# A change to a kernel

A Trainium2 kernel in raw Bass. Each change is traced through the code before it is run; then its result is given, and at the end why.

## The inputs

From the reference program:

~~~python
kernel_name = 'mk_adj_preln_d1_adj_r2_df2ebb'
_drawn_inputs = setup_inputs
def setup_inputs(seed: int=0):
    np.random.seed(seed)
    _w = jnp.asarray
    def _rec_inputs():
        import jax
        import jax.numpy as jnp
        _gk = jax.random.key(seed)
        x = -0.0001538 + 1 * jax.random.normal(jax.random.fold_in(_gk, 1), (32, 256, 384), jnp.float32)
        _a = jax.random.bernoulli(jax.random.fold_in(_gk, 2), 0.0625, (32, 256, 256))
        _a = jnp.logical_or(_a, jnp.eye(256, dtype=bool))
        adj = _a
        return (x, adj)
    x, adj = _rec_inputs()
    def _L0_gnn_setup():
        import jax, jax.numpy as jnp
        import numpy as np
        B, S, H = (4, 1024, 384)
        NUM_HEADS = 6
        HEAD_SIZE = H // NUM_HEADS
        NEG = -9000000000000000.0
        def _heads(x):
            b, s, _ = x.shape
            return x.reshape(b, s, NUM_HEADS, HEAD_SIZE).transpose(0, 2, 1, 3)
        key = jax.random.key(seed)
        ks = jax.random.split(key, 10)
        seq_inputs = jax.random.normal(ks[0], (B, S, H), dtype=jnp.float32)
        gm = jax.random.randint(ks[1], (B, S, S), 0, 2) > 0
        graph_mask = gm | jnp.eye(S, dtype=bool)[None]
        sc = 1.0 / np.sqrt(H)
        Wq = jax.random.normal(ks[2], (H, H), dtype=jnp.float32) * sc
        bq = jnp.zeros((H,), dtype=jnp.float32)
        Wk = jax.random.normal(ks[3], (H, H), dtype=jnp.float32) * sc
        bk = jnp.zeros((H,), dtype=jnp.float32)
        Wv = jax.random.normal(ks[4], (H, H), dtype=jnp.float32) * sc
        bv = jnp.zeros((H,), dtype=jnp.float32)
        Wf = jax.random.normal(ks[5], (H, H), dtype=jnp.float32) * sc
        bf = jnp.zeros((H,), dtype=jnp.float32)
        return {'seq_inputs': seq_inputs, 'Wq': Wq, 'bq': bq, 'Wk': Wk, 'bk': bk, 'Wv': Wv, 'bv': bv, 'Wf': Wf, 'bf': bf, 'graph_mask': graph_mask}
    _L0_gnn_all = _L0_gnn_setup()
    _L0_gnn_in = {k: v for k, v in _L0_gnn_all.items() if k in ('Wq', 'bq', 'Wk', 'bk', 'Wv', 'bv', 'Wf', 'bf')}
    del _L0_gnn_all
    return {'x': x, 'adj': adj, 'L0_gnn_Wq': _L0_gnn_in['Wq'], 'L0_gnn_bq': _L0_gnn_in['bq'], 'L0_gnn_Wk': _L0_gnn_in['Wk'], 'L0_gnn_bk': _L0_gnn_in['bk'], 'L0_gnn_Wv': _L0_gnn_in['Wv'], 'L0_gnn_bv': _L0_gnn_in['bv'], 'L0_gnn_Wf': _L0_gnn_in['Wf'], 'L0_gnn_bf': _L0_gnn_in['bf']}
def setup_inputs(seed=0):
    import zlib
    import numpy as np
    out = dict(_drawn_inputs(seed))
    spreads = {'L0_gnn_bq': (0.0, 0.8),
     'L0_gnn_bk': (0.0, 0.8),
     'L0_gnn_bv': (0.0, 0.1),
     'L0_gnn_bf': (0.0, 0.1)}
    factors = {}
    for name, (base, spread) in spreads.items():
        noise = np.random.default_rng([zlib.crc32(name.encode()), seed]).standard_normal(out[name].shape)
        drawn = base * np.exp(spread * noise) if base else spread * noise
        out[name] = jnp.asarray(drawn.astype(out[name].dtype))
    for name, factor in factors.items():
        out[name] = (out[name] * factor).astype(out[name].dtype)
    return out
~~~

## The kernel

This version passes the check below. Parts that the changes do not touch are left out, as marked.

~~~python
import math
from contextlib import ExitStack
import concourse.bass as bass
from concourse import mybir
F32 = mybir.dt.float32
F16 = mybir.dt.float16
I32 = mybir.dt.int32
ALU = mybir.AluOpType
ACT = mybir.ActivationFunctionType
AX_X = mybir.AxisListType.X
P = 128
HEADS = 6
EPS = 1e-5
NEG = -9000000000000000.0
H_SCALE = 2.0 ** 10
P_SCALE = 2.0 ** 14
P_RAISE = math.log(P_SCALE)
TOP = 2.0 ** 14
LEAST = 2.0 ** -60
LEAST_QK = 2.0 ** -10
W_COL = (0, 1, 4)
EXPONENT = 0x7F800000
WARM_UPS = 22
WARM_UPS_MORE = 14
FAR = 3.0e38
RING = 4
def gnn_attention(nc, x, adj, Wq, bq, Wk, bk, Wv, bv, Wf, bf, out):
    B, S, H = x.shape
    D = H // HEADS
    C = H // P
    QT = S // P
    V1 = D + 1
    UNITS = QT * C
    GROUPS = UNITS // 2
    LAG = 4
    assert D * 2 == P and QT == 2 and C == 3 and B % 2 == 0
    ctx = ExitStack()
    with ctx:
        def sb(name, shape, dt):
            return ctx.enter_context(nc.sbuf_tensor(name, shape, dt))
        def bank(name):
            return ctx.enter_context(nc.psum_tensor(name, [P, 512], F32))
        def sem(name):
            return ctx.enter_context(nc.semaphore(name))
        w_raw = sb("w_raw", [P, 4, C, H], F32)
        w_hi = sb("w_hi", [P, 4, C, H], F16)
        w_lo = sb("w_lo", [P, 4, C, H], F16)
# ... lines 48 to 55 left out
        ident = sb("ident", [P, P], F32)
# ... lines 57 to 70 left out
        out_unscale = sb("out_unscale", [P, 1], F32)
        x_in = [sb(f"x_in{p}", [P, QT, H], F32) for p in range(RING)]
        adj_in = [sb(f"adj_in{p}", [P, QT, S], adj.dtype) for p in range(2)]
        residual = [sb(f"residual{p}", [P, QT, H], F32) for p in range(RING)]
# ... lines 75 to 80 left out
        normed = sb("normed", [P, QT, H], F32)
# ... lines 82 to 87 left out
        logits = [sb(f"logits{u}", [P, 2, S], F32) for u in range(3)]
        least = [sb(f"least{u}", [P, 2], F32) for u in range(3)]
        raised = [sb(f"raised{u}", [P, 2], F32) for u in range(3)]
        probs = [sb(f"probs{u}", [P, 2, S], F32) for u in range(3)]
        p_rows = [sb(f"p_rows{u}", [P, 2, 2, S], F16) for u in range(UNITS)]
        p_cols = [sb(f"p_cols{u}", [P, 2, 2, QT, P], F16) for u in range(UNITS)]
        inv_sum = [sb(f"inv_sum{t}", [P, HEADS], F32) for t in range(QT)]
        context = [sb(f"context{t}", [P, HEADS, D], F32) for t in range(QT)]
        ct_hi = [sb(f"ct_hi{t}", [P, C, P], F16) for t in range(QT)]
        ct_lo = [sb(f"ct_lo{t}", [P, C, P], F16) for t in range(QT)]
        result = [sb(f"result{t}", [P, H], F32) for t in range(QT)]
        score_bank = [bank("scores0"), bank("scores1")]
        peak_bank = bank("peaks")
        ctx_bank = bank("ctx")
        ring = [bank(f"ring{n}") for n in range(4)]
        R_HT = ring[0:2]
        R_QK = [ring[0], ring[3], ring[2]]
        R_V = [ring[3], ring[2]]
        R_CT = [ring[1], ring[0]]
        R_OUT = [ring[1], ring[3]]
        ctx_ps = ctx_bank[:, 0:HEADS * V1].rearrange("p (h d) -> p h d", h=HEADS)
        w_in = [sem(f"w_in{n}") for n in range(4)]
        small_in = sem("small_in")
        x_loaded = [sem(f"x_loaded{p}") for p in range(RING)]
        adj_loaded = [sem(f"adj_loaded{p}") for p in range(2)]
        p_placed = [sem(f"p_placed{u}") for u in range(UNITS)]
        out_stored = [sem(f"out_stored{t}") for t in range(QT)]
        dve_chain = sem("dve_chain")
        pool_const = sem("pool_const")
        peak_ready = sem("peak_ready")
        peaks_spread = sem("peaks_spread")
        peaks_joined = sem("peaks_joined")
        pool_chain = sem("pool_chain")
        scales_ready = sem("scales_ready")
        factors_ready = sem("factors_ready")
        wide_ready = sem("wide_ready")
# ... lines 124 to 134 left out
        residual_ready = sem("residual_ready")
        ht_ready = sem("ht_ready")
        h_hi_ready = sem("h_hi_ready")
        h_lo_ready = sem("h_lo_ready")
        qk_ready = sem("qk_ready")
        qk32_ready = sem("qk32_ready")
        qk_hi_ready = sem("qk_hi_ready")
        qk_lo_ready = sem("qk_lo_ready")
        v_ready = sem("v_ready")
        v_hi_ready = sem("v_hi_ready")
        v_lo_ready = sem("v_lo_ready")
        scores_ready = sem("scores_ready")
        logits_ready = sem("logits_ready")
        probs_ready = sem("probs_ready")
        raised_ready = sem("raised_ready")
        p_hi_ready = sem("p_hi_ready")
        p_lo_ready = sem("p_lo_ready")
        ctx_ready = sem("ctx_ready")
        inv_ready = sem("inv_ready")
        context_ready = sem("context_ready")
        ct_ready = sem("ct_ready")
        ct_hi_ready = sem("ct_hi_ready")
        ct_lo_ready = sem("ct_lo_ready")
        out_ready = sem("out_ready")
        result_ready = sem("result_ready")
        class Batch:
            def __init__(self, k):
                self.k, self.parity, self.slot = k, k % 2, k % RING
            def __add__(self, n):
                return Batch(self.k + n)
            def exists(self):
                return 0 <= self.k < B
            def count(self, per, extra=0):
                return self.k * per + extra
            def dma_count(self, buffers):
                return (self.k // buffers + 1) * 16
        def wait(eng, s, value):
            if value > 0:
                eng.wait_ge(s, value)
        def pair(j):
            return slice(j * P, (j + 1) * P)
        def w_scale(n):
            return f_scale[:, 0:1] if n == 3 else qkv_scale[:, W_COL[n]:W_COL[n] + 1]
        def cycles(cycle):
            for k in range(0, B + 2):
                cycle(Batch(k))
        x_v = x.rearrange("b (t p) h -> b p t h", p=P)
        adj_v = adj.rearrange("b (t p) k -> b p t k", p=P)
        out_v = out.rearrange("b (t p) h -> b t p h", p=P)
        block = ctx.enter_context(nc.Block())
        @block.sync
        def _(sp):
            def load_x(b):
                sp.dma_start(x_in[b.slot][:], x_v[b.k]).then_inc(x_loaded[b.slot], 16)
            def load_adj(b):
                sp.dma_start(adj_in[b.parity][:], adj_v[b.k]).then_inc(adj_loaded[b.parity], 16)
            def store(b, t):
                wait(sp, result_ready, b.count(2, t + 1))
                sp.dma_start(out_v[b.k, t], result[t][:]).then_inc(out_stored[t], 16)
            def transpose_probs(b, u):
                wait(sp, p_lo_ready, b.count(UNITS, u + 1))
                sp.dma_start_transpose(p_cols[u][:].rearrange("p w a s q -> p (w a s) q"),
                                       p_rows[u][:].rearrange("p w a k -> p (w a k)")).then_inc(p_placed[u], 16)
            def load_w(n, W):
                sp.dma_start(w_raw[:, n], W.rearrange("(c p) n -> p c n", p=P)).then_inc(w_in[n], 16)
            load_x(Batch(0))
            load_w(0, Wq)
            load_w(1, Wk)
            load_w(2, Wv)
            load_w(3, Wf)
            load_adj(Batch(0))
            for k in range(1, RING):
                load_x(Batch(k))
            load_adj(Batch(1))
            sp.wait_ge(mask_ready, 2)
            load_adj(Batch(2))
            def cycle(b):
                here, before, front = b.exists(), (b + -1).exists(), (b + 1).exists()
                if before:
                    transpose_probs(b + -1, 4)
                if (b + -2).exists():
                    store(b + -2, 0)
                if before:
                    transpose_probs(b + -1, 5)
                if here:
                    transpose_probs(b, 0)
                if (b + -2).exists():
                    store(b + -2, 1)
                if here and (b + 4).exists():
                    wait(sp, residual_ready, b.count(2, 2))
                    load_x(b + 4)
                if here:
                    transpose_probs(b, 1)
                if here:
                    transpose_probs(b, 2)
                if (b + 3).exists() and front:
                    wait(sp, mask_ready, (b + 1).count(2, 2))
                    load_adj(b + 3)
                if here:
                    transpose_probs(b, 3)
            cycles(cycle)
            for t in range(QT):
                sp.wait_ge(out_stored[t], 16 * (B + 1))
        @block.gpsimd
        def _(pool):
            def normalise(b):
                wait(pool, var_ready, b.count(2, 2))
                pool.tensor_tensor(rstd[:], var_s[:], half[:], ALU.pow).then_inc(rstd_ready, 1)
                pool.wait_ge(rstd_ready, b.count(1, 1))
                wait(pool, ht_ready, b.count(2, 0))
                for t in range(QT):
                    pool.tensor_scalar(normed[:, t], x_in[b.slot][:, t], neg_mean[:, t:t + 1],
                                       rstd[:, t:t + 1], ALU.add, ALU.mult).then_inc(norm_ready, 1)
            def make_mask(b):
                wait(pool, adj_loaded[b.parity], b.dma_count(2))
                wait(pool, logits_ready, (b + -1).count(2 * UNITS, 0))
                for t in range(QT):
                    pool.tensor_scalar(mask[b.parity][:, t], adj_in[b.parity][:, t], -1.0,
                                       mask_scale[:, 0:1], ALU.add, ALU.mult).then_inc(mask_ready, 1)
            def split_lo(b, j):
                wait(pool, qk_hi_ready, b.count(C, j + 1))
                pool.tensor_tensor(split[b.parity][j][:, 0:4:3, :], qk32[j][:], split[b.parity][j][:, 1:3, :],
                                   ALU.subtract).then_inc(qk_lo_ready, 1)
            def add_bias(b):
                wait(pool, x_loaded[b.slot], b.dma_count(RING))
                if (b + -RING).exists():
                    wait(pool, result_ready, (b + -RING).count(2, 2))
                for t in range(QT):
                    pool.tensor_tensor(residual[b.slot][:, t], x_in[b.slot][:, t], bf_full[:],
                                       ALU.add).then_inc(residual_ready, 1)
            def probs_lo(b, u):
                wait(pool, p_hi_ready, b.count(UNITS, u + 1))
                pool.tensor_tensor(p_rows[u][:, 1], probs[u % 3][:], p_rows[u][:, 0],
                                   ALU.subtract).then_inc(p_lo_ready, 1)
            pool.memset(ident[:], 0.0).then_inc(pool_const, 1)
            pool.memset(half[:], -0.5).then_inc(pool_const, 1)
            pool.memset(ones_row[:], 1.0).then_inc(pool_const, 1)
            pool.memset(p_raise[:], P_RAISE).then_inc(pool_const, 1)
            pool.wait_ge(pool_const, 4)
            pool.affine_select(out=ident[:], in_=ident[:], compare_op=ALU.not_equal, fill=1.0, base=0,
                               pattern=[[-1, P]], channel_multiplier=1).then_inc(pool_const, 1)
            normalise(Batch(0))
            def chained(count):
                pool.wait_ge(pool_chain, count)
            pool.wait_ge(small_in, 64)
            pool.wait_ge(scales_ready, 1)
            pool.tensor_tensor(qkv_ratio[:, 0:2], qkv_scale[:, 2:4], qkv_unscale[:, 0:2],
                               ALU.mult).then_inc(pool_chain, 1)
            pool.tensor_tensor(logit_product[:, 0:1], qkv_unscale[:, 2:3], qkv_unscale[:, 3:4],
                               ALU.mult).then_inc(pool_chain, 1)
            pool.tensor_tensor(logit_product[:, 1:2], qkv_scale[:, 2:3], qkv_scale[:, 3:4],
                               ALU.mult).then_inc(pool_chain, 1)
            for n in range(2):
                pool.tensor_scalar(qk_bias_s[:, n], qk_bias[:, n], qkv_scale[:, 2 + n:3 + n], None,
                                   ALU.mult).then_inc(factors_ready, 1)
            chained(3)
            pool.tensor_scalar(qkv_ratio[:, 0:2], qkv_ratio[:, 0:2], 1.0 / H_SCALE, None,
                               ALU.mult).then_inc(factors_ready, 1)
            pool.tensor_scalar(logit_unscale[:], logit_product[:, 0:1], -1.0 / D ** 0.5, None,
                               ALU.mult).then_inc(factors_ready, 1)
            pool.tensor_scalar(mask_scale[:], logit_product[:, 1:2], -NEG * D ** 0.5, None,
                               ALU.mult).then_inc(factors_ready, 1)
            pool.wait_ge(factors_ready, 5)
            make_mask(Batch(0))
# ... lines 299 to 304 left out
            def cycle(b):
                here, before, front = b.exists(), (b + -1).exists(), (b + 1).exists()
                if before:
                    probs_lo(b + -1, 5)
                if (b + 2).exists():
                    normalise(b + 2)
                if here:
                    probs_lo(b, 0)
                if front:
                    make_mask(b + 1)
                if here:
                    probs_lo(b, 1)
                if front:
                    split_lo(b + 1, 0)
                if here:
                    probs_lo(b, 2)
                if front:
                    split_lo(b + 1, 1)
                if here:
                    probs_lo(b, 3)
                if front:
                    add_bias(b + 1)
                if here:
                    probs_lo(b, 4)
                if front:
                    split_lo(b + 1, 2)
            cycles(cycle)
        @block.scalar
        def _(act):
            def exps(b, u):
                wait(act, p_lo_ready, b.count(UNITS, u - 2))
                wait(act, logits_ready, b.count(2 * UNITS, 2 * u + 2))
                act.activation(raised[u % 3][:], least[u % 3][:], ACT.Identity,
                               bias=p_raise[:, 0:1]).then_inc(raised_ready, 1)
                wait(act, raised_ready, b.count(UNITS, u + 1))
                for a in range(2):
                    act.activation(probs[u % 3][:, a], logits[u % 3][:, a], ACT.Exp,
                                   bias=raised[u % 3][:, a:a + 1], scale=-1.0).then_inc(probs_ready, 1)
            def probs_hi(b, u):
                wait(act, probs_ready, b.count(2 * UNITS, 2 * u + 2))
                act.activation(p_rows[u][:, 0], probs[u % 3][:], ACT.Copy).then_inc(p_hi_ready, 1)
            def h_hi_part(b):
                for n, (c0, c1, src) in enumerate(((0, 2, R_HT[0]), (2, 3, R_HT[1]))):
                    wait(act, ht_ready, b.count(2, n + 1))
                    act.activation(h_hi[b.parity][:, c0:c1].rearrange("p c s -> p (c s)"),
                                   src[:, 0:(c1 - c0) * S], ACT.Relu).then_inc(h_hi_ready, 1)
            def qk_full(b, j):
                wait(act, qk_ready, b.count(C, j + 1))
                for n in range(2):
                    act.activation(qk32[j][:, n], R_QK[j][:, n * S:(n + 1) * S], ACT.Identity,
                                   bias=qk_bias_s[:, n, j:j + 1], scale=qkv_ratio[:, n:n + 1])\
                       .then_inc(qk32_ready, 1)
            def v_hi_part(b, t):
                wait(act, v_ready, b.count(2, t + 1))
                act.activation(v_hi[b.parity][:, t, :, 0:D], R_V[t][:, 0:H].rearrange("p (h d) -> p h d", d=D),
                               ACT.Copy, scale=qkv_ratio[:, 2:3]).then_inc(v_hi_ready, 1)
            def context_hi(b, t):
                wait(act, ct_ready, b.count(2, t + 1))
                act.activation(ct_hi[t][:].rearrange("p c q -> p (c q)"), R_CT[t][:, 0:H],
                               ACT.Copy).then_inc(ct_hi_ready, 1)
            def weights_hi(n, cols=slice(0, H)):
                act.activation(w_hi[:, n, :, cols], w_raw[:, n, :, cols], ACT.Copy,
                               scale=w_scale(n)).then_inc(w_hi_ready, 1)
            def load_column(dst, src):
                act.dma_start(dst, src.rearrange("(c p) -> p c", p=P),
                              allow_slow_non_contiguous=True).then_inc(small_in, 16)
# ... lines 371 to 375 left out
            act.wait_ge(pool_const, 5)
            act.activation(bv_wide[:, 0], zeros[:], ACT.Exp).then_inc(table_loaded, 1)
            act.wait_ge(table_loaded, 1)
            h_hi_part(Batch(0))
# ... lines 380 to 386 left out
            for c in range(C):
                act.activation(bv_wide[:, c], zeros[:], ACT.Identity,
                               bias=bv_col[:, c:c + 1]).then_inc(wide_ready, 1)
            qk_full(Batch(0), 1)
            qk_full(Batch(0), 2)
            act.wait_ge(bias_ps_ready, 1)
            act.activation(bf_full[:], ctx_bank[:, 0:H], ACT.Copy).then_inc(bf_ready, 1)
            act.wait_ge(scales_ready, 2)
            weights_hi(2)
            def cycle(b):
                here, before, front = b.exists(), (b + -1).exists(), (b + 1).exists()
                if front:
                    h_hi_part(b + 1)
                if here:
                    exps(b, 0)
                    probs_hi(b, 0)
                if here:
                    if b.k != 0:
                        v_hi_part(b, 1)
                    exps(b, 1)
                    probs_hi(b, 1)
                if b.k == 0:
                    v_hi_part(b, 0)
                    v_hi_part(b, 1)
                if front:
                    qk_full(b + 1, 0)
                if before:
                    context_hi(b + -1, 0)
                if here:
                    exps(b, 2)
                    probs_hi(b, 2)
                if front:
                    qk_full(b + 1, 1)
                if here:
                    exps(b, 3)
                    probs_hi(b, 3)
                if front:
                    qk_full(b + 1, 2)
                if here:
                    exps(b, 4)
                    probs_hi(b, 4)
                if b.k == 0:
                    act.wait_ge(scales_ready, 3)
                    weights_hi(3)
                if before:
                    context_hi(b + -1, 1)
                if here:
                    exps(b, 5)
                    probs_hi(b, 5)
                if front:
                    v_hi_part(b + 1, 0)
            cycles(cycle)
        @block.vector
        def _(dve):
            chain = [0]
            def step(*instructions):
                for i in instructions:
                    i.then_inc(dve_chain, 1)
                chain[0] += len(instructions)
                dve.wait_ge(dve_chain, chain[0])
            def mask_and_max(b, u):
                t, j = u // C, u % C
                wait(dve, scores_ready, b.count(GROUPS, u // 2 + 1))
                if u == 0:
                    wait(dve, mask_ready, b.count(2, 2))
                wait(dve, probs_ready, b.count(2 * UNITS, 2 * u - 4))
                for a in range(2):
                    dve.tensor_tensor_reduce(
                        out=logits[u % 3][:, a], in0=score_bank[a][:, u % 2 * S:(u % 2 + 1) * S],
                        in1=mask[b.parity][:, t], scale=logit_unscale[:, 0:1], scalar=FAR,
                        op0=ALU.add, op1=ALU.min, accum_out=least[u % 3][:, a:a + 1]).then_inc(logits_ready, 1)
            def h_lo_part(b):
                for n, (c0, c1, src) in enumerate(((0, 2, R_HT[0]), (2, 3, R_HT[1]))):
                    wait(dve, h_hi_ready, b.count(2, n + 1))
                    dve.scalar_tensor_tensor(
                        out=h_lo[b.parity][:, c0:c1].rearrange("p c s -> p (c s)"), in0=src[:, 0:(c1 - c0) * S],
                        scalar=0.0, in1=h_hi[b.parity][:, c0:c1].rearrange("p c s -> p (c s)"),
                        op0=ALU.max, op1=ALU.subtract).then_inc(h_lo_ready, 1)
            def qk_hi_part(b, j):
                wait(dve, qk32_ready, b.count(2 * C, 2 * j + 2))
                dve.tensor_copy(split[b.parity][j][:, 1:3], qk32[j][:]).then_inc(qk_hi_ready, 1)
            def v_lo_part(b, t):
                wait(dve, v_hi_ready, b.count(2, t + 1))
                dve.scalar_tensor_tensor(
                    out=v_lo[b.parity][:, t], in0=R_V[t][:, 0:H].rearrange("p (h d) -> p h d", d=D),
                    scalar=qkv_ratio[:, 2:3], in1=v_hi[b.parity][:, t, :, 0:D],
                    op0=ALU.mult, op1=ALU.subtract).then_inc(v_lo_ready, 1)
            def divide(b, t):
                wait(dve, ctx_ready, b.count(UNITS, C * (t + 1)))
                dve.reciprocal(inv_sum[t][:], ctx_ps[:, :, D]).then_inc(inv_ready, 1)
                dve.wait_ge(inv_ready, b.count(2, t + 1))
                dve.tensor_tensor(context[t][:], ctx_ps[:, :, 0:D],
                                  inv_sum[t][:].unsqueeze(2).to_broadcast([P, HEADS, D]),
                                  ALU.mult).then_inc(context_ready, 1)
            def context_lo(b, t):
                wait(dve, ct_hi_ready, b.count(2, t + 1))
                dve.tensor_tensor(ct_lo[t][:].rearrange("p c q -> p (c q)"), R_CT[t][:, 0:H],
                                  ct_hi[t][:].rearrange("p c q -> p (c q)"),
                                  ALU.subtract).then_inc(ct_lo_ready, 1)
            def finish(b, t):
                wait(dve, out_ready, b.count(2, t + 1))
                wait(dve, residual_ready, b.count(2, t + 1))
                wait(dve, out_stored[t], b.count(16, 16))
                dve.scalar_tensor_tensor(out=result[t][:], in0=R_OUT[t][:, 0:H], scalar=out_unscale[:, 0:1],
                                         in1=residual[b.slot][:, t], op0=ALU.mult,
                                         op1=ALU.add).then_inc(result_ready, 1)
            def layer_stats(b, parts):
                if 0 in parts:
                    wait(dve, x_loaded[b.slot], b.dma_count(RING))
                for t in parts:
                    dve.bn_stats(out=stats[:, t], in_=x_in[b.slot][:, t]).then_inc(moments, 1)
                if 1 not in parts:
                    return
# ... lines 500 to 504 left out
                dve.tensor_scalar(var_s[:], mean_var[:, :, 1], EPS, H_SCALE ** -2, ALU.add,
                                  ALU.mult).then_inc(var_ready, 1)
                dve.tensor_scalar(neg_mean[:], mean_var[:, :, 0], -1.0, None,
                                  ALU.mult).then_inc(var_ready, 1)
            def weight_peak(n, out):
                dve.wait_ge(w_in[n], 16)
                dve.tensor_reduce(out, w_raw[:, n].rearrange("p c n -> p (c n)"), AX_X, ALU.max,
                                  apply_absolute_value=True).then_inc(peak_ready, 1)
            def powers(cols, bounds, scales, unscales, nth):
                step(dve.tensor_scalar(bounds[:, cols].bitcast(I32), bounds[:, cols].bitcast(I32), EXPONENT, None,
                                       ALU.bitwise_and))
                step(dve.tensor_scalar(unscales[:, cols], bounds[:, cols], 1.0 / TOP, None, ALU.mult))
                dve.reciprocal(scales[:, cols], unscales[:, cols]).then_inc(scales_ready, 1)
                dve.wait_ge(scales_ready, nth)
            def join_peaks(spread, cols, nth):
                dve.wait_ge(peaks_spread, nth)
                n = cols.stop - cols.start
                dve.tensor_reduce(peak_all[:, cols], spread[:, 0:n * P].rearrange("p (n q) -> p n q", n=n), AX_X,
                                  ALU.max).then_inc(peaks_joined, 1)
                dve.wait_ge(peaks_joined, nth)
            def weights_lo(n, nth, cols=slice(0, H)):
                dve.wait_ge(w_hi_ready, nth)
                dve.scalar_tensor_tensor(
                    out=w_lo[:, n, :, cols], in0=w_raw[:, n, :, cols], scalar=w_scale(n),
                    in1=w_hi[:, n, :, cols], op0=ALU.mult, op1=ALU.subtract).then_inc(w_lo_ready, 1)
            for t in range(QT):
                dve.sem_inc(out_stored[t], 16)
            step(dve.memset(zeros[:], 0.0))
            for p in range(2):
                dve.memset(v_hi[p][:, :, :, D:V1], 1.0).then_inc(ones_ready, 1)
            layer_stats(Batch(0), (0, 1))
            weight_peak(0, peak[:, 0:1])
# ... lines 537 to 563 left out
            def scale_output():
                join_peaks(ring[1], slice(5, 6), 3)
                step(dve.tensor_scalar(f_bound[:], peak_all[:, 5:6], LEAST, None, ALU.max))
                powers(slice(0, 1), f_bound, f_scale, f_unscale, 3)
                step(dve.tensor_tensor(out_unscale[:], qkv_unscale[:, 5:6], f_unscale[:], ALU.mult))
            def cycle(b):
                here, before, front = b.exists(), (b + -1).exists(), (b + 1).exists()
                if here:
                    mask_and_max(b, 0)
                if before:
                    divide(b + -1, 0)
                if front:
                    h_lo_part(b + 1)
                if here:
                    mask_and_max(b, 1)
                if b.k == 0:
                    v_lo_part(b, 0)
                if here:
                    v_lo_part(b, 1)
                if (b + -2).exists():
                    finish(b + -2, 1)
                if b.k == 0:
                    weight_peak(3, peak[:, 5:6])
                    layer_stats(b + 2, (0, 1))
                if here:
                    mask_and_max(b, 2)
                if front:
                    qk_hi_part(b + 1, 0)
                if before:
                    context_lo(b + -1, 0)
                if here:
                    mask_and_max(b, 3)
                if before:
                    divide(b + -1, 1)
                if front:
                    qk_hi_part(b + 1, 1)
                if (b + 3).exists():
                    layer_stats(b + 3, (0,))
                if b.k == 0:
                    scale_output()
                if here:
                    mask_and_max(b, 4)
                if front:
                    qk_hi_part(b + 1, 2)
                if (b + 3).exists():
                    layer_stats(b + 3, (1,))
                if here:
                    mask_and_max(b, 5)
                if b.k == 0:
                    weights_lo(3, 8)
                if before:
                    finish(b + -1, 0)
                    context_lo(b + -1, 1)
                if front:
                    v_lo_part(b + 1, 0)
            cycles(cycle)
        @block.tensor
        def _(pe):
            def three(out_ap, a_hi, a_lo, m_hi, m_lo, first, last):
                pe.matmul(out_ap, a_hi, m_hi, start=first, stop=False)
                pe.matmul(out_ap, a_hi, m_lo, start=False, stop=False)
                return pe.matmul(out_ap, a_lo, m_hi, start=False, stop=last)
            def transpose_h(b):
                for t in range(QT):
                    wait(pe, norm_ready, b.count(2, t + 1))
                for n, (c0, c1, dst) in enumerate(((0, 2, R_HT[0]), (2, 3, R_HT[1]))):
                    if (b + -3).exists():
                        if n == 0:
                            wait(pe, ct_lo_ready, (b + -3).count(2, 2))
                        else:
                            wait(pe, result_ready, (b + -3).count(2, 1))
                    for c in range(c0, c1):
                        for t in range(QT):
                            o = (c - c0) * S + t * P
                            mm = pe.transpose(dst[:, o:o + P], normed[:, t, c * P:(c + 1) * P], ident[:])
                    mm.then_inc(ht_ready, 1)
            def project_qk(b, j, parts=(0, 1)):
                if j == 0:
                    wait(pe, h_lo_ready, b.count(2, 2))
                if j == 1 and (b + -3).exists():
                    wait(pe, result_ready, (b + -3).count(2, 2))
                elif j == 1 and (b + -1).exists():
                    wait(pe, v_lo_ready, (b + -1).count(2, 1))
                if j == 2 and (b + -1).exists():
                    wait(pe, v_lo_ready, (b + -1).count(2, 2))
                for n in parts:
                    if not (b + -1).exists():
# ... lines 651 to 655 left out
                if 1 in parts:
                    mm.then_inc(qk_ready, 1)
            def project_v(b, t, chunks=range(C)):
                if not (b + -1).exists():
                    pe.wait_ge(w_lo_ready, 7)
                    pe.wait_ge(ones_ready, 2)
                if 0 in chunks:
                    wait(pe, qk32_ready, b.count(2 * C, 4 + 2 * t))
                for c in chunks:
                    tok = slice(t * P, (t + 1) * P)
                    mm = three(R_V[t][:, 0:H], h_hi[b.parity][:, c, tok], h_lo[b.parity][:, c, tok],
                               w_hi[:, 2, c], w_lo[:, 2, c], c == 0, c == C - 1)
                if C - 1 in chunks:
                    mm.then_inc(v_ready, 1)
            def scores(b, g):
                for u in (2 * g, 2 * g + 1):
                    if u < C:
                        wait(pe, qk_hi_ready, b.count(C, u + 1))
                        wait(pe, qk_lo_ready, b.count(C, u + 1))
                wait(pe, logits_ready, b.count(2 * UNITS, 4 * g))
                for u in (2 * g, 2 * g + 1):
                    t, tile = u // C, split[b.parity][u % C]
                    for n, (q, k) in enumerate(((1, 2), (1, 3), (0, 2))):
                        for a in range(2):
                            own = slice(D * a, D * a + D)
                            mm = pe.matmul(score_bank[a][:, u % 2 * S:(u % 2 + 1) * S],
                                           tile[own, q, t * P:(t + 1) * P], tile[own, k],
                                           start=(n == 0), stop=(n == 2))
                mm.then_inc(scores_ready, 1)
            def apply_probs(b, u):
                t, j = u // C, u % C
                wait(pe, p_placed[u], b.count(16, 16))
                if u == 0:
                    wait(pe, v_lo_ready, b.count(2, 2))
                if j == 0:
                    wait(pe, context_ready, b.count(2, t))
                for a in range(2):
                    h = 2 * j + a
                    for s in range(QT):
                        hi, lo = p_cols[u][:, 0, a, s], p_cols[u][:, 1, a, s]
                        vh, vl = v_hi[b.parity][:, s, h], v_lo[b.parity][:, s, h]
                        pe.matmul(ctx_ps[:, h], hi, vh, start=(s == 0), stop=False)
                        pe.matmul(ctx_ps[:, h, 0:D], hi, vl, start=False, stop=False)
                        mm = pe.matmul(ctx_ps[:, h], lo, vh, start=False, stop=(s == QT - 1))
                mm.then_inc(ctx_ready, 1)
            def transpose_context(b, t):
                wait(pe, context_ready, b.count(2, t + 1))
                if t == 0 and (b + -1).exists():
                    wait(pe, result_ready, (b + -1).count(2, 1))
                if t == 1 and (b + 2).exists():
                    wait(pe, qk32_ready, (b + 2).count(2 * C, 2))
                for c in range(C):
                    mm = pe.transpose(R_CT[t][:, c * P:(c + 1) * P],
                                      context[t][:, 2 * c:2 * c + 2].rearrange("p h d -> p (h d)"), ident[:])
                mm.then_inc(ct_ready, 1)
            def project_out(b, t):
                wait(pe, ct_lo_ready, b.count(2, t + 1))
                if t == 1 and (b + 2).exists():
                    wait(pe, v_lo_ready, (b + 2).count(2, 1))
                for c in range(C):
                    mm = three(R_OUT[t][:, 0:H], ct_hi[t][:, c], ct_lo[t][:, c],
                               w_hi[:, 3, c], w_lo[:, 3, c], c == 0, c == C - 1)
                mm.then_inc(out_ready, 1)
            pe.wait_ge(dve_chain, 1)
            for _ in range(WARM_UPS):
                pe.matmul(ring[2][:, 0:P], zeros[:], zeros[:], start=True, stop=True)
            def spread_peaks(bank, cols):
                for n in range(cols.start, cols.stop):
                    o = (n - cols.start) * P
                    mm = pe.transpose(bank[:, o:o + P], peak[:, n:n + 1].to_broadcast([P, P]), ident[:])
                mm.then_inc(peaks_spread, 1)
            pe.wait_ge(pool_const, 5)
            transpose_h(Batch(0))
# ... lines 729 to 738 left out
            for c in range(C):
                mm = pe.matmul(ctx_bank[:, 0:H], bv_wide[:, c], w_raw[:, 3, c], start=False, stop=(c == C - 1))
            mm.then_inc(bias_ps_ready, 1)
            pe.wait_ge(peak_ready, 5)
            pe.wait_ge(peaks_joined, 1)
            spread_peaks(peak_bank, slice(4, 5))
            def cycle(b):
                here, before, front = b.exists(), (b + -1).exists(), (b + 1).exists()
                def attend(u):
                    if here and u % 2 == 0:
                        scores(b, u // 2)
                    if u < LAG:
                        if before:
                            apply_probs(b + -1, UNITS - LAG + u)
                    elif here:
                        apply_probs(b, u - LAG)
                attend(0)
                if front:
                    transpose_h(b + 1)
                if (b + -2).exists():
                    project_out(b + -2, 1)
                attend(1)
                if b.k == 0:
                    project_v(b, 0)
                    project_v(b, 1)
                if front:
                    project_qk(b + 1, 0)
                attend(2)
                if before:
                    transpose_context(b + -1, 0)
                if front:
                    project_qk(b + 1, 1)
                if b.k == 0:
                    pe.wait_ge(peak_ready, 6)
                    spread_peaks(ring[1], slice(5, 6))
                attend(3)
                if front:
                    project_qk(b + 1, 2)
                if b.k == 0:
                    pe.wait_ge(bf_ready, 1)
                attend(4)
                if b.k == 1:
                    pe.wait_ge(w_lo_ready, 8)
                if before:
                    project_out(b + -1, 0)
                if front:
                    project_v(b + 1, 0, (0,))
                attend(5)
                if before:
                    transpose_context(b + -1, 1)
                if front:
                    project_v(b + 1, 0, (1, 2))
                    project_v(b + 1, 1)
            cycles(cycle)
_INS = ['x', 'adj', 'L0_gnn_Wq', 'L0_gnn_bq', 'L0_gnn_Wk', 'L0_gnn_bk', 'L0_gnn_Wv', 'L0_gnn_bv',
        'L0_gnn_Wf', 'L0_gnn_bf']
def kernel(**inputs):
    import numpy as _np
    import concourse.bacc as _bacc
    from concourse import mybir as _mybir
    from concourse.bass_utils import run_bass_kernel_spmd as _run
    nc = _bacc.Bacc("TRN2", target_bir_lowering=False, num_devices=1)
    arrays, args = {}, []
    for name in _INS:
        a = _np.ascontiguousarray(inputs[name])
        arrays[f"in_{name}_dram"] = a
        args.append(nc.dram_tensor(f"in_{name}_dram", a.shape, _mybir.dt.from_np(a.dtype), kind="ExternalInput").ap())
    args.append(nc.dram_tensor("out_0_dram", inputs['x'].shape, F32, kind="ExternalOutput").ap())
    gnn_attention(nc, *args)
    r = _run(nc, [arrays], core_ids=[0])
    return r.results[0]["out_0_dram"]
~~~

## The check

Each version is built for the chip and then run in the instruction-level simulator with its race detector on. The run must end, and the outputs must be finite and agree with the reference within bounds. A version can fail by a data race, a semaphore race, a deadlock, NaN or inf, wrong values, a read of memory that it has not written, or a refusal by the build. The simulator fills memory that was never written with NaN and refuses most reads of bytes that still belong to an earlier tile.

## Change 1, to the kernel above

~~~diff
--- before.py
+++ after.py
@@ -105,7 +105,6 @@
         R_V = [ring[3], ring[2]]
         R_CT = [ring[1], ring[0]]
         R_OUT = [ring[1], ring[3]]
-        ctx_ps = ctx_bank[:, 0:HEADS * V1].rearrange("p (h d) -> p h d", h=HEADS)
         w_in = [sem(f"w_in{n}") for n in range(4)]
         small_in = sem("small_in")
         x_loaded = [sem(f"x_loaded{p}") for p in range(RING)]
@@ -149,6 +148,9 @@
         raised_ready = sem("raised_ready")
         p_hi_ready = sem("p_hi_ready")
         p_lo_ready = sem("p_lo_ready")
+        pt_ready = sem("pt_ready")
+        pt_hi_ready = sem("pt_hi_ready")
+        pt_lo_ready = sem("pt_lo_ready")
         ctx_ready = sem("ctx_ready")
         inv_ready = sem("inv_ready")
         context_ready = sem("context_ready")
@@ -171,12 +173,18 @@
         def wait(eng, s, value):
             if value > 0:
                 eng.wait_ge(s, value)
+        LAST, PREV = Batch(B - 1), Batch(B - 2)
+        last_pt = {4: ring[2], 5: score_bank[0]}
+        UP_TO, FROM = slice(0, 2), slice(2, 3)
+        def ctx_of(b, t):
+            bank = peak_bank if b.k == B - 1 and t == 0 else ctx_bank
+            return bank[:, 0:HEADS * V1].rearrange("p (h d) -> p h d", h=HEADS)
         def pair(j):
             return slice(j * P, (j + 1) * P)
         def w_scale(n):
             return f_scale[:, 0:1] if n == 3 else qkv_scale[:, W_COL[n]:W_COL[n] + 1]
         def cycles(cycle):
-            for k in range(0, B + 2):
+            for k in range(0, B - 1):
                 cycle(Batch(k))
         x_v = x.rearrange("b (t p) h -> b p t h", p=P)
         adj_v = adj.rearrange("b (t p) k -> b p t k", p=P)
@@ -233,6 +241,20 @@
                 if here:
                     transpose_probs(b, 3)
             cycles(cycle)
+            def store_last(t):
+                sp.wait_ge(result_ready, LAST.count(2, t + 1))
+                sp.dma_start(out_v[LAST.k, t], normed[:, t]).then_inc(out_stored[t], 16)
+            transpose_probs(PREV, 4)
+            store(PREV + -1, 0)
+            transpose_probs(PREV, 5)
+            transpose_probs(LAST, 0)
+            store(PREV + -1, 1)
+            for u in (1, 2, 3):
+                transpose_probs(LAST, u)
+            store(PREV, 0)
+            store(PREV, 1)
+            store_last(0)
+            store_last(1)
             for t in range(QT):
                 sp.wait_ge(out_stored[t], 16 * (B + 1))
         @block.gpsimd
@@ -329,6 +351,20 @@
                 if front:
                     split_lo(b + 1, 2)
             cycles(cycle)
+            def raise_last(u):
+                pool.wait_ge(logits_ready, LAST.count(2 * UNITS, 2 * u + 2))
+                pool.tensor_scalar(raised[u % 3][:], least[u % 3][:], P_RAISE, None, ALU.add).then_inc(raised_ready, 1)
+            probs_lo(PREV, 5)
+            raise_last(0)
+            raise_last(1)
+            probs_lo(LAST, 0)
+            raise_last(2)
+            probs_lo(LAST, 1)
+            raise_last(3)
+            probs_lo(LAST, 2)
+            raise_last(4)
+            probs_lo(LAST, 3)
+            raise_last(5)
         @block.scalar
         def _(act):
             def exps(b, u):
@@ -436,6 +472,38 @@
                 if front:
                     v_hi_part(b + 1, 0)
             cycles(cycle)
+            def exps_last(u):
+                act.wait_ge(raised_ready, LAST.count(UNITS, u + 1))
+                act.wait_ge(p_lo_ready, LAST.count(UNITS, u - 2))
+                for a in range(2):
+                    act.activation(probs[u % 3][:, a], logits[u % 3][:, a], ACT.Exp,
+                                   bias=raised[u % 3][:, a:a + 1], scale=-1.0).then_inc(probs_ready, 1)
+            def turned_hi(u, nth):
+                act.wait_ge(pt_ready, nth)
+                act.activation(p_cols[u][:, 0].rearrange("p a s q -> p (a s q)"), last_pt[u][:],
+                               ACT.Copy).then_inc(pt_hi_ready, 1)
+            def context_hi_last(chunks, nth):
+                act.wait_ge(ct_ready, LAST.count(2, nth))
+                act.activation(ct_hi[1][:, chunks].rearrange("p c q -> p (c q)"),
+                               R_CT[1][:, chunks.start * P:chunks.stop * P], ACT.Copy).then_inc(ct_hi_ready, 1)
+            exps_last(0)
+            probs_hi(LAST, 0)
+            v_hi_part(LAST, 1)
+            exps_last(1)
+            probs_hi(LAST, 1)
+            exps_last(2)
+            probs_hi(LAST, 2)
+            context_hi(PREV, 0)
+            exps_last(3)
+            probs_hi(LAST, 3)
+            exps_last(4)
+            exps_last(5)
+            turned_hi(4, 1)
+            context_hi(PREV, 1)
+            turned_hi(5, 2)
+            context_hi(LAST, 0)
+            context_hi_last(UP_TO, 2)
+            context_hi_last(FROM, 3)
         @block.vector
         def _(dve):
             chain = [0]
@@ -473,6 +541,7 @@
                     op0=ALU.mult, op1=ALU.subtract).then_inc(v_lo_ready, 1)
             def divide(b, t):
                 wait(dve, ctx_ready, b.count(UNITS, C * (t + 1)))
+                ctx_ps = ctx_of(b, t)
                 dve.reciprocal(inv_sum[t][:], ctx_ps[:, :, D]).then_inc(inv_ready, 1)
                 dve.wait_ge(inv_ready, b.count(2, t + 1))
                 dve.tensor_tensor(context[t][:], ctx_ps[:, :, 0:D],
@@ -617,6 +686,56 @@
                 if front:
                     v_lo_part(b + 1, 0)
             cycles(cycle)
+            def turned_lo(u, nth):
+                dve.wait_ge(pt_hi_ready, nth)
+                dve.tensor_tensor(p_cols[u][:, 1].rearrange("p a s q -> p (a s q)"), last_pt[u][:],
+                                  p_cols[u][:, 0].rearrange("p a s q -> p (a s q)"),
+                                  ALU.subtract).then_inc(pt_lo_ready, 1)
+            def divide_last(chunks, units, nth):
+                h = slice(2 * chunks.start, 2 * chunks.stop)
+                ctx_ps = ctx_of(LAST, 1)
+                dve.wait_ge(ctx_ready, LAST.count(UNITS, units))
+                dve.reciprocal(inv_sum[1][:, h], ctx_ps[:, h, D]).then_inc(inv_ready, 1)
+                dve.wait_ge(inv_ready, LAST.count(2, nth))
+                dve.tensor_tensor(context[1][:, h], ctx_ps[:, h, 0:D],
+                                  inv_sum[1][:, h].unsqueeze(2).to_broadcast([P, h.stop - h.start, D]),
+                                  ALU.mult).then_inc(context_ready, 1)
+            def context_lo_last(chunks, nth):
+                dve.wait_ge(ct_hi_ready, LAST.count(2, nth))
+                dve.tensor_tensor(ct_lo[1][:, chunks].rearrange("p c q -> p (c q)"),
+                                  R_CT[1][:, chunks.start * P:chunks.stop * P],
+                                  ct_hi[1][:, chunks].rearrange("p c q -> p (c q)"),
+                                  ALU.subtract).then_inc(ct_lo_ready, 1)
+            def finish_last(t):
+                dve.wait_ge(out_ready, LAST.count(2, t + 1))
+                dve.wait_ge(residual_ready, LAST.count(2, t + 1))
+                dve.scalar_tensor_tensor(out=normed[:, t], in0=R_OUT[t][:, 0:H], scalar=out_unscale[:, 0:1],
+                                         in1=residual[LAST.slot][:, t], op0=ALU.mult,
+                                         op1=ALU.add).then_inc(result_ready, 1)
+            mask_and_max(LAST, 0)
+            mask_and_max(LAST, 1)
+            divide(PREV, 0)
+            v_lo_part(LAST, 1)
+            mask_and_max(LAST, 2)
+            mask_and_max(LAST, 3)
+            finish(PREV + -1, 1)
+            context_lo(PREV, 0)
+            mask_and_max(LAST, 4)
+            mask_and_max(LAST, 5)
+            divide(PREV, 1)
+            finish(PREV, 0)
+            turned_lo(4, 1)
+            context_lo(PREV, 1)
+            divide(LAST, 0)
+            turned_lo(5, 2)
+            finish(PREV, 1)
+            divide_last(UP_TO, 5, 2)
+            context_lo(LAST, 0)
+            context_lo_last(UP_TO, 2)
+            divide_last(FROM, 6, 3)
+            context_lo_last(FROM, 3)
+            finish_last(0)
+            finish_last(1)
         @block.tensor
         def _(pe):
             def three(out_ap, a_hi, a_lo, m_hi, m_lo, first, last):
@@ -684,10 +803,16 @@
                 mm.then_inc(scores_ready, 1)
             def apply_probs(b, u):
                 t, j = u // C, u % C
-                wait(pe, p_placed[u], b.count(16, 16))
+                ctx_ps = ctx_of(b, t)
+                if b.k == B - 1 and u >= 4:
+                    pe.wait_ge(pt_lo_ready, u - 3)
+                else:
+                    wait(pe, p_placed[u], b.count(16, 16))
                 if u == 0:
                     wait(pe, v_lo_ready, b.count(2, 2))
-                if j == 0:
+                if b.k == B - 1 and u == C:
+                    pe.wait_ge(context_ready, b.count(2, 0))
+                elif j == 0 and b.k != B - 1:
                     wait(pe, context_ready, b.count(2, t))
                 for a in range(2):
                     h = 2 * j + a
@@ -790,6 +915,56 @@
                     project_v(b + 1, 0, (1, 2))
                     project_v(b + 1, 1)
             cycles(cycle)
+            def turn_probs(u):
+                if u == 4:
+                    pe.wait_ge(v_lo_ready, LAST.count(2, 2))
+                else:
+                    pe.wait_ge(logits_ready, LAST.count(2 * UNITS, 2 * UNITS))
+                for a in range(2):
+                    pe.wait_ge(probs_ready, LAST.count(2 * UNITS, 2 * u + a + 1))
+                    for n in range(QT):
+                        o = (a * QT + n) * P
+                        mm = pe.transpose(last_pt[u][:, o:o + P], probs[u % 3][:, a, n * P:(n + 1) * P], ident[:])
+                mm.then_inc(pt_ready, 1)
+            def transpose_context_last(chunks, nth):
+                pe.wait_ge(context_ready, LAST.count(2, nth))
+                for c in range(chunks.start, chunks.stop):
+                    mm = pe.transpose(R_CT[1][:, c * P:(c + 1) * P],
+                                      context[1][:, 2 * c:2 * c + 2].rearrange("p h d -> p (h d)"), ident[:])
+                mm.then_inc(ct_ready, 1)
+            def project_out_last(chunks, nth):
+                pe.wait_ge(ct_lo_ready, LAST.count(2, nth))
+                for c in range(chunks.start, chunks.stop):
+                    mm = three(R_OUT[1][:, 0:H], ct_hi[1][:, c], ct_lo[1][:, c],
+                               w_hi[:, 3, c], w_lo[:, 3, c], c == 0, c == C - 1)
+                if chunks.stop == C:
+                    mm.then_inc(out_ready, 1)
+            scores(LAST, 0)
+            apply_probs(PREV, 2)
+            project_out(PREV + -1, 1)
+            scores(LAST, 1)
+            transpose_context(PREV, 0)
+            apply_probs(PREV, 3)
+            apply_probs(PREV, 4)
+            scores(LAST, 2)
+            apply_probs(PREV, 5)
+            project_out(PREV, 0)
+            apply_probs(LAST, 0)
+            transpose_context(PREV, 1)
+            turn_probs(4)
+            apply_probs(LAST, 1)
+            turn_probs(5)
+            apply_probs(LAST, 2)
+            project_out(PREV, 1)
+            transpose_context(LAST, 0)
+            apply_probs(LAST, 3)
+            apply_probs(LAST, 4)
+            transpose_context_last(UP_TO, 2)
+            apply_probs(LAST, 5)
+            project_out(LAST, 0)
+            project_out_last(UP_TO, 2)
+            transpose_context_last(FROM, 3)
+            project_out_last(FROM, 3)
 _INS = ['x', 'adj', 'L0_gnn_Wq', 'L0_gnn_bq', 'L0_gnn_Wk', 'L0_gnn_bk', 'L0_gnn_Wv', 'L0_gnn_bv',
         'L0_gnn_Wf', 'L0_gnn_bf']
 def kernel(**inputs):
~~~

### Trace

1. Hunks in order.
   - `ctx_ps` becomes `ctx_of(b, t)`: `peak_bank` for the last batch at t=0, otherwise `ctx_bank`.
   - New semaphores `pt_ready`, `pt_hi_ready`, `pt_lo_ready`. `last_pt` is {4: ring[2], 5: score_bank[0]}.
   - `cycles` runs k=0..30 instead of 0..33, for B=32.
   - The sync queue gets a written-out tail; the last stores read `normed`.
   - Pool gets a tail with `raise_last`, writing `raised`.
   - Scalar gets a tail with `turned_hi` writing `p_cols[4]` and `p_cols[5]`, and a chunked context copy.
   - Vector gets a tail with `turned_lo`, `divide_last`, `context_lo_last` and `finish_last`.
   - `apply_probs` has altered waits, and the tensor queue gets a tail.

2. Coverage of removed cycles 31, 32 and 33. Cycle 30 still does the work for batch 31 under `front`: `transpose_h`, `project_qk`, `project_v`, `add_bias`, `make_mask`, `v_lo_part(31,0)`. It also applies units 0 and 1 of batch 30. Left over are, among others, units 2..5 of batch 30, `project_out(29,1)`, `finish(29,1)`, `v_hi_part(31,1)`, `v_lo_part(31,1)`, `probs_lo(30,5)`, transposes (30,4) and (30,5), and the batch 29 stores. Each is in a tail. `project_qk` and `layer_stats` are partly left out, but the diff does not edit them.

3. `raised_ready` now has two incrementing engines. Could Pool's first increment mix with Scalar's for batch 30? Pool runs `probs_lo(PREV, 5)` first, which waits `p_hi_ready` at 186, and that follows Scalar's last `raised` increment. The waits for 187..192 therefore need Pool's increments in order.

4. Slots `raised[u % 3]` and `least[u % 3]`. `raise_last(0)` overwrites slot 0, last read by exps(30,3). It waits `logits_ready` 374, whose `mask_and_max(31,0)` waited `probs_ready` 368, the end of unit 3. For u=3, mask 3 waits `probs_ready` 374, so exps 0 has read slot 0; that exp follows Pool's read of `least[0]`. For u=5, mask 5 waits 378, the end of unit 2. Ordered both ways. `exps_last` has no direct logits wait, but `raised_ready` carries it through Pool.

5. `probs` slots. `exps_last(4)` waits `p_lo_ready` LAST 2 (unit 1, slot 1), and `exps_last(5)` waits LAST 3 (unit 2, slot 2). Pool issues `probs_lo(LAST,1)` and `(LAST,2)` before the raises they need. Units 4 and 5 have no high or low rows; their slots are not overwritten before the PE reads them.

6. `turn_probs(4)` writes ring[2]. The last readers are the two v parts of batch 31, and `v_lo_ready` LAST 2 covers both, since `v_lo` waits on `v_hi`. `turn_probs(5)` writes score_bank[0]; `logits_ready` 384 says units 4 and 5 have been read. The probs waits are 9, 10 and 11, 12 past 372, as `exps_last` increments them. Offsets 0, 128, 256, 384 fill exactly 512 fp32 columns, and (a, s, q) matches the `p_cols` layout with keys on partitions.

7. `p_cols[4]` and `p_cols[5]`: can Scalar overwrite them under a reader? `apply_probs(PREV, 4)` and `(PREV, 5)` precede both turns on the PE, and those waited for the DMA's full count. The Trainium skill's TensorE page says matmuls start and end in program order, so `pt_ready` implies those reads ended. `turned_lo` reads one PSUM input and one f16 SBUF input, which Vector may do. `apply_probs(LAST, 4)` waits `pt_lo_ready` 1 and `(LAST, 5)` waits 2; each follows the high half.

8. Context banks. Units 0..2 of batch 31 write `peak_bank`, whose setup readers finished long before (join feeds the scales). Dropping the u=0 wait therefore exposes nothing in `ctx_bank`, which `divide(PREV,1)` still reads. At u=3 the PE waits `context_ready` 62, the end of that divide. `divide(LAST,0)` reads `peak_bank`; units 3 to 5 write `ctx_bank`, a different bank.

9. Partial division: `divide_last(UP_TO, 5, 2)` reads heads 0..3 of `ctx_bank` while unit 5 is still due in it. Can PE and Vector meet there? The PE issues `transpose_context_last(UP_TO, 2)` before `apply_probs(LAST, 5)`, waiting `context_ready` 64, incremented by the end of that division. Unit 5's start clears bits, not data, and heads 0..3 are already consumed.

10. Rings at the end. ring[0] as `R_CT[1]`: `transpose_context_last(UP_TO)` follows `project_out(PREV,1)`, which waited `ct_lo_ready` 62, so its old readers are done. The FROM transpose into ring[0] follows `project_out_last(UP_TO, 2)`, which waited `ct_lo_ready` 64; Scalar and Vector have both read the first two chunks.
    ring[3]: `project_out(PREV,1)` needs `finish(29,1)` done. Its wait on `ct_lo_ready` 62 is met by an instruction later than that finish on Vector's strict FIFO. The last output likewise follows `finish(PREV,1)` through count 64. Its accumulation is split by a transpose into ring[0], another bank, so chunk 2 with `first` False still adds.
    ring[1]: `transpose_context(LAST,0)` waits `result_ready` 61, and `project_out(LAST,0)` waits `ct_lo_ready` 63.

11. Counts. `context_ready`, `inv_ready`, `ct_ready`, `ct_hi_ready` and `ct_lo_ready` run 63, 64, 65 in batch 31: t=0, UP_TO, FROM. Every wait names those. `out_ready` ends at 64, because only FROM increments for t=1.

12. Deadlock walk. Vector's `context_lo(PREV,0)` before mask 4 needs Scalar past `probs_hi(LAST,2)`, which needs only mask 2 and `probs_lo(LAST,0)`. `turned_lo(4)` before `context_lo(PREV,1)` needs `turned_hi(4)`, whose PE turn follows `transpose_context(PREV,1)`, and that needs only `divide(PREV,1)`, earlier on Vector. `divide(LAST,0)` needs unit 2, before `project_out(PREV,1)` on the PE. `turned_lo(5)` and `finish(PREV,1)` then precede `divide_last(UP_TO)`; their PE producers precede unit 4. Sync's `store(29,1)` holds transposes 1..3 only until `finish(29,1)`, which needs mask 3 and `project_out(29,1)`. No cycle.

13. `normed` as output: its last PE readers were batch 31's transposes in cycle 30, whose results feed `out_ready`. No normalise follows. `store_last` waits `result_ready` 63 and 64; `out_stored` reaches 16 + 32·16 = 528, the final wait.

14. No fault found. The riskiest access is the division of half of `ctx_bank` with unit 5 pending, closed by `pe.wait_ge(context_ready, LAST.count(2, nth))`. The forecast is a pass.

Verdict before the run: it passes the check (chance of passing: 90 in 100).

### Result

The version failed with a data race.

~~~text
RaceCondition: Single-core race (core 0)
WRITE(p_rows3) without proper synchronization with prior op READ(p_rows3) that updates p_placed3 to 496, but this WRITE only waited on p_placed3 >= 480. The prior op is SDMA packets on HWDGE queue of SP (qSPDynamicHW) engines 0,1,2,3,4,5,6,7,8,9,10,11,12,13,14,15 (#309 on engine 0).
Prior Instruction I-661 :  SP DmaTransposeAnt wait:S[p_lo_ready]>=184 out=[dt.float16@p_cols3_set:[[1024, 128], [128, 8], [1, 128]]] in=[dt.float16@p_rows3_set:[[1024, 128], [1, 1024]]] tile_src_rows=16 tile_src_cols=128  update:S[p_placed3]+=16
Current Instruction I-3938 : ACT Activation wait:S[probs_ready]>=380 out=[dt.float16@p_rows3_set:[[1024, 128], [1, 512]]] in=[dt.float32@probs0_set:[[512, 128], [1, 512]], 0, 1, 0] func=ActivationFunctionType.Copy  update:S[p_hi_ready]++1
~~~

## Trying a fix

The prior DMA is `transpose_probs(PREV, 3)`: its `p_lo_ready` 184 is 30·6+4, and it brings `p_placed3` to 31·16 = 496. The current write is `probs_hi(LAST, 3)`, with `probs_ready` 31·12+8 = 380. It knows only 480, batch 29's count. `probs_hi` has no wait on `p_placed`; in a cycle the order comes from the PE, where `attend(1)` runs `apply_probs(b-1, 3)`, with its wait on 496, before `attend(2)` issues `scores(b, 1)`, which leads through mask and exp to the write. The tail's `scores(LAST, 1)` precedes `apply_probs(PREV, 3)`. A repair must restore that order. Moving the apply also keeps its reads of `p_cols3` ahead of the next transpose. Units 0, 1 and 2 keep their order; LAST units 4 and 5 write no `p_rows`.

~~~diff
--- before.py
+++ after.py
@@ -943,7 +943,7 @@
             apply_probs(PREV, 2)
             project_out(PREV + -1, 1)
+            apply_probs(PREV, 3)
             scores(LAST, 1)
             transpose_context(PREV, 0)
-            apply_probs(PREV, 3)
             apply_probs(PREV, 4)
             scores(LAST, 2)
~~~

`scores_ready` 95 now follows the PE's wait for `p_placed3` 496, so both the row write and the next transpose into `p_cols3` are ordered. The moved apply waits `context_ready` 61 from `divide(PREV, 0)`, which needs only masks 0 and 1 and unit 2, all issued earlier; no cycle arises. No count or space changes. A later fault in the long tail may have been hidden by this one, which is the main risk. Chance of passing: 88 in 100.

The patched version passed the check.

The run confirms the moved wait: no race is reported and the values agree, though the patched version was not run on a chip. The patch cures the fault by putting `apply_probs(PREV, 3)` back ahead of `scores(LAST, 1)`, as in the cycle. It gives up one overlap of the tail: `scores(LAST, 1)` and `transpose_context(PREV, 0)` no longer go ahead of unit 3's placement. Neither buffer needs `transpose_context(PREV, 0)` to come after the apply. The move is also not the only possible repair: a wait for `ctx_ready` 184 before `probs_hi(LAST, 3)` would order both buffers too, since unit 3's matmuls of batch 30 raise it after the PE's wait for `p_placed3` 496. That variant was not run.

## Why change 1 failed

The rule comes from the message and from the Trainium skill's DMA page: a DMA's own semaphore shows that it is finished with its bytes only at the full completion count. Scalar never waits on `p_placed`, so before the change the PE queue's order was all that protected the rows, carried on by `logits_ready` and Scalar's exponentials. On a chip, a late DMA could transpose batch 31's rows into batch 30's columns; that is possible rather than certain.

The trace in hindsight. No step visited `p_rows`. Step 5 traced `probs` slots and noted that "Units 4 and 5 have no high or low rows"; units 0 to 3 are still rewritten by `probs_hi(LAST, u)` over rows that batch 30's DMAs read. Step 2 checked that the left-over calls were each "in a tail", which shows presence but not order. Step 7 asked the right question of `p_cols[4]` and `p_cols[5]`, but not of unit 3.

Comparing `attend` with the tail, call by call, would have shown the swap. Step 14's "No fault found" is false.

To carry over. When a steady loop is unrolled into a reordered tail, list for each buffer that a DMA reads or writes the queue position of the wait on its full completion count. Then check that the next conflicting access either waits for that count itself or is still ordered, directly or through a chain of semaphores and queues, after that position.
